# A change to a kernel

A Trainium2 kernel in raw Bass. Each change is traced through the code before it is run; then its result is given, and at the end why.

## The inputs

The reference program's inputs, by name, type and shape:

~~~text
x: float32 [1250, 512]
src: int32 [40000]
dst: int32 [40000]
edge_attr_128: float32 [40000, 128]
edge_weight: float32 [40000]
L0_gnn_wc: float32 [512, 512]
L0_gnn_wn: float32 [512, 512]
L0_gnn_bias: float32 [512]
L1_gnn_Wq: float32 [2, 512, 512]
L1_gnn_bq: float32 [2, 512]
L1_gnn_Wk: float32 [2, 512, 512]
L1_gnn_Wv: float32 [2, 512, 512]
L1_gnn_Wo: float32 [2, 512, 512]
L1_gnn_bo: float32 [2, 512]
L1_gnn_W1: float32 [2, 256, 512]
L1_gnn_b1: float32 [2, 256]
L1_gnn_W2: float32 [2, 512, 256]
L1_gnn_b2: float32 [2, 512]
L1_gnn_g1: float32 [2, 512]
L1_gnn_beta1: float32 [2, 512]
L1_gnn_g2: float32 [2, 512]
L1_gnn_beta2: float32 [2, 512]
L1_gnn_ln_g: float32 [512]
L1_gnn_ln_b: float32 [512]
L2_gnn_W: float32 [512, 512]
L2_gnn_b: float32 [512]
L3_gnn_W_edge: float32 [128, 512]
L3_gnn_b_edge: float32 [512]
L3_gnn_eps: float32 []
L3_gnn_W1: float32 [512, 1024]
L3_gnn_b1: float32 [1024]
L3_gnn_g1: float32 [1024]
L3_gnn_be1: float32 [1024]
L3_gnn_W2: float32 [1024, 512]
L3_gnn_b2: float32 [512]
L3_gnn_g2: float32 [512]
L3_gnn_be2: float32 [512]
L3_gnn_gA: float32 [512]
L3_gnn_bA: float32 [512]
L3_gnn_M1: float32 [512, 1024]
L3_gnn_M2: float32 [1024, 512]
L3_gnn_gB: float32 [512]
L3_gnn_bB: float32 [512]
~~~

## The kernel

This version passes the check below. Parts that the changes do not touch are left out, as marked.

~~~python
import collections
import concourse.bass as bass
from concourse import mybir
F32 = mybir.dt.float32
F32R = mybir.dt.float32r
F16 = mybir.dt.float16
BF16 = mybir.dt.bfloat16
I32 = mybir.dt.int32
U32 = mybir.dt.uint32
U16 = mybir.dt.uint16
ALU = mybir.AluOpType
ACT = mybir.ActivationFunctionType
AX = mybir.AxisListType.X
P = 128
N = 1250
D = 512
E = 40000
NB = -(-N // P)
NP = NB * P
KC = D // P
EC = 320
EP = E // EC
assert EP * EC == E and EP <= P
GT = 4
GE = GT * P
# ... lines 26 to 30 left out
NG = (E + NB * (GE - 1)) // GE
NT = NG * GT
NPAIR = NG + 2 * NB
NTX = NT + GT
assert NT <= 512 and NG % 4 == 0
H = 8
DH = D // H
HP = H // 2
FF = 256
LAYERS = 2
ED = 128
# ... lines 42 to 47 left out
class Steps:
    def __init__(self, nc, eng, sem):
        self.sem, self.eng, self.n = nc.alloc_semaphore(sem) if isinstance(sem, str) else sem, eng, 0
# ... lines 51 to 56 left out
class Region:
    times = collections.Counter()
    def __init__(self, nc, start, end):
        self.nc, self.at, self.end = nc, start, end
    def take(self, name, shape, dt):
        size = {F32: 4, F32R: 4, I32: 4, U32: 4, F16: 2, BF16: 2, U16: 2}[dt]
        for n in shape[1:]:
            size *= n
        Region.times[name] += 1
        again = f"_{Region.times[name]}" if Region.times[name] > 1 else ""
        t = self.nc.alloc_sbuf_tensor_at(name + again, shape, dt, offset=self.at)
        self.at += -(-size // 32) * 32
        assert self.at <= self.end, (name, self.at, self.end)
        return t
class Norm:
# ... lines 72 to 76 left out
    def stats(self, dve, me, b, *rows):
        for j, piece in enumerate(rows):
            me.mark(dve.bn_stats(self.pieces[:, b, j, :], piece))
        dve.wait_ge(me.sem, me.n)
        me.mark(dve.bn_aggr(self.mean_var[:, b, :], self.pieces[:, b, 0:len(rows), :]))
    def variance(self, dve, me, ready, first=0, end=None):
        dve.wait_ge(me.sem, me.n)
        dve.tensor_scalar(self.var[:, first:end], self.mean_var[:, first:end, 1], EPS, None, ALU.add).then_inc(ready, 1)
    def invert(self, dve, me, first=0, end=None):
        me.then(dve.reciprocal(self.dev[:, first:end], self.dev[:, first:end]))
    def affine(self, dve, me, b, rows, gain, shift):
        me.then(dve.scalar_tensor_tensor(rows, rows, self.mean_var[:, b, 0:1], gain, ALU.subtract, ALU.mult))
        return dve.scalar_tensor_tensor(rows, rows, self.dev[:, b:b + 1], shift, ALU.mult, ALU.add)
    def apply(self, dve, b, rows):
        return dve.tensor_scalar(rows, rows, self.mean_var[:, b, 0:1], self.dev[:, b:b + 1], ALU.subtract, ALU.mult)
def gate(eng, sem, value, passed):
    eng.wait_ge(sem, value)
    eng.sem_inc(passed, 1)
# ... lines 95 to 130 left out
PE_COLS = 168
PARTS = 5
SHOTS, UPDATE = 9, 4
def updates_to(column):
# ... lines 135 to 144 stand in the diff
        if n % 8 == 0 and i:
            pool.wait_ge(scattered[u], 128 * i)
        pool.indirect_dma_start(
            out=slots_dram, out_offset=bass.IndirectOffsetOnAxis(ap=edge_pos[:, c:c + 1], axis=0),
            in_=rec[:, c, :], in_offset=None, bounds_check=slots - 1, oob_is_err=False).then_inc(scattered[u], 16)
def sort_edges(nc, k, a):
    S = nc.alloc_semaphore
# ... lines 152 to 162 left out
    r = Region(nc, k.beta_end, k.acc_end)
# ... lines 164 to 175 left out
    slot_row, slot_tile, pos3 = r.take("slot_row", [P, EC], F32), r.take("slot_tile", [P, EC], F32), r.take("pos3", [P, EC], U32)
    ew_high, ew_low = r.take("ew_high", [P, EC], F32R), r.take("ew_low", [P, EC], F32R)
    rings = Region(nc, k.beta_end, k.beta_end + 4 * 512 * CLEARED)
    row_hot = rings.take("row_hot", [P, SHOTS, NT], F32R)
    col_hot = rings.take("col_hot", [P, SHOTS, P], BF16)
    col_part = rings.take("col_part", [P, SHOTS, PARTS, P], F32R)
# ... lines 182 to 204 left out
    with nc.Block() as block:
        T, THROUGH, AHEAD, M, PAIRS, FROM = range(6)
# ... lines 207 to 232 left out
        def _(pool):
            constants(pool, k, made)
            pool.iota(k.rec[:, :, 3], pattern=[[1, EC]], base=0, channel_multiplier=0,
                      allow_small_or_imprecise_dtypes=True).then_inc(id_made, 1)
            pool.wait_ge(id_made, 1)
            pool.wait_ge(columns_made, 1)
            pool.tensor_scalar(k.rec[:, :, 3], k.rec[:, :, 3], id_col[:, 1:2], None, ALU.add).then_inc(id_made, 1)
            pool.wait_ge(w_high_made, 1)
            pool.tensor_tensor(ew_low[:], ew_s[:], ew_high[:].bitcast(F32), ALU.subtract).then_inc(w_low_made, 1)
            pool.wait_ge(id_made, 2)
            pool.wait_ge(rec_copied, 2)
            pool.wait_ge(pos_ready, 1)
            pool.wait_ge(prefilled, 16)
            scatter_edges(pool, PE_COLS, pos3, k.rec, k.slots3_dram, P * NT, scattered)
            for u in range(2):
                pool.wait_ge(scattered[u], 16 * len([n for n in range(EC - PE_COLS) if n // 8 % 2 == u]))
            pool.wait_ge(placed, 1)
            pool.memset(acc_c[:, CLEARED - BY_DVE_LAST - BY_POOL:CLEARED - BY_DVE_LAST, :], 0.0)
        @block.vector
        def _(dve):
# ... lines 253 to 315 left out
            assert terms == NK3
# ... lines 317 to 324 left out
            def column(c):
                u = c % SHOTS
                if c >= SHOTS:
                    dve.wait_ge(cols_weighted, c - SHOTS + 1)
                dve.tensor_scalar(col_hot[0:EP, u, :], k.row128[0:EP, :], slot_row[0:EP, c:c + 1], None, ALU.is_equal).then_inc(cols_hot, 1)
                if c >= SHOTS:
                    dve.wait_ge(tile_placed, updates_to(c - SHOTS))
# ... lines 332 to 338 left out
            for c in range(SHOTS):
                column(c)
# ... lines 341 to 356 left out
            me.then(dve.tensor_reduce(group, reached[:], axis=AX, op=ALU.add))
            me.then(dve.tensor_tensor(group, group, k.part_of[:, 0:1], ALU.add))
            me.then(dve.tensor_scalar(of_pair[:, 0:1], group, float(NG), float(GT), ALU.min, ALU.mult))
            me.then(dve.tensor_scalar(group, group, float(NG), None, ALU.min))
# ... lines 361 to 386 left out
            me.then(dve.tensor_scalar(k.blk_f[:], k.groups_row[0:1, 0:NG], first_group[0:1, 1:2], None, ALU.is_ge))
            for b in range(2, NB):
                me.then(dve.scalar_tensor_tensor(k.blk_f[:], k.groups_row[0:1, 0:NG], first_group[0:1, b:b + 1], k.blk_f[:], ALU.is_ge, ALU.add))
# ... lines 390 to 393 left out
            for c in range(SHOTS, PE_COLS):
                column(c)
                n = dense_behind(c - DVE_BEHIND)
                if n is not None and NB <= n < 2 * NB:
# ... lines 398 to 421 left out
        def _(pe):
# ... lines 423 to 452 left out
            for n in range(FIRST_DENSE - 1):
                dense(n)
            sum_terms(0, 8)
            dense(FIRST_DENSE - 1)
            sum_terms(8, NK3).then_inc(pos_summed, 1)
            pe.wait_ge(pos_ready, 1)
            for c in range(PE_COLS):
                u = c % SHOTS
# ... lines 461 to 467 left out
                if n is not None and n < 2 * NB:
# ... lines 469 to 479 left out
        def _(act):
# ... lines 481 to 490 left out
            for n in range(FIRST_DENSE):
# ... lines 492 to 495 left out
            for c in range(PE_COLS):
                u = c % SHOTS
                act.wait_ge(cols_hot, c + 1)
                if c >= SHOTS:
                    act.wait_ge(tile_placed, updates_to(c - SHOTS))
# ... lines 501 to 503 left out
                if c >= ACT_BEHIND:
                    n = dense_behind(c - ACT_BEHIND)
                    if n is not None and n < NB:
# ... lines 507 to 511 left out
            for q, (part, to) in enumerate(zip(MOVED, (k.src_idx, k.slot_dst, k.id_idx))):
                act.wait_ge(merged, q + 1)
                act.copy(to[:], slots[:, :, part])
def edge_matrices(nc, k):
    S = nc.alloc_semaphore
# ... lines 517 to 524 left out
    with nc.Block() as block:
        @block.vector
        def _(dve):
            held = dve.alloc_register("pair_word")
            def load(turn):
                dve.reg_load(held, words[0:1, bass.ds(turn, 1)])
            def word_held():
                return dve.snap(held, min_val=0, max_val=2 ** 31 - 1)
            def group_at(word, shift):
                return ((word >> shift) & 127).with_bounds(min_val=0, max_val=NG), ((word >> shift + 7) & 3).with_bounds(min_val=0, max_val=2)
            def build(g, u, group, third):
                tile0, col = dve.snap(group * GT), dve.snap(third * C3)
                def of_tiles(values):
                    return values[:, bass.ds(tile0, GT)].unsqueeze(1).to_broadcast([P, P, GT])
                dve.tensor_tensor(hot_dst[:, u], k.row_of_each[:], of_tiles(k.slot3_dst), ALU.is_equal).then_inc(hots_built, 1)
                for j in range(GT):
# ... lines 541 to 543 left out
                    last = dve.tensor_scalar(hot_src[:, u, j, 0:C3], k.node_row[:, bass.ds(col, C3)], k.slot3_src[:, bass.ds(tile0 + j, 1)], None, ALU.is_equal)
                last.then_inc(hots_built, 1)
            def add(g, u, block_of, third, following=None):
                to = dve.snap(block_of * NP + third * C3)
                dve.wait_ge(added, g * 2 + 4)
                for c, acc in enumerate((acc_c, acc_a)):
                    dve.wait_ge(chunk_done, g * 2 + c + 5)
                    rows = acc[:, bass.ds(to, C3)]
                    dve.tensor_tensor(rows, k.bank[:, 2 * u + c, 0:C3], rows, ALU.add).then_inc(added, 1)
                    if c == 0 and following is not None:
                        load(following)
            def add_first(g, word):
                add(g, 0, (word >> 27).with_bounds(min_val=0, max_val=NB - 1), ((word >> 25) & 3).with_bounds(min_val=0, max_val=2))
            def add_second(g, word, following=None):
                add(g, 1, ((word >> 9) & 15).with_bounds(min_val=0, max_val=NB - 1), ((word >> 7) & 3).with_bounds(min_val=0, max_val=2), following)
            dve.sem_inc(added, 4)
            load(NPAIR // 2)
            build(0, 0, *group_at(word_held(), 0))
            load(0)
# ... lines 563 to 573 left out
        def _(act):
            with act.Fori(0, NPAIR // 2) as i:
                for u in range(2):
                    g = i * 2 + u
                    act.wait_ge(chunk_done, g * 2 + 2)
                    tile0 = act.value_load(k.tile0[0:1, bass.ds(g, 1)], min_val=0, max_val=NT)
                    act.wait_ge(hots_built, g * 2 + 1)
                    for j in range(GT):
                        for q in range(2):
                            last = act.activation(hot_rest[:, u, j, q, :], hot_dst[:, u, :, j], ACT.Copy, scale=k.slot_w[:, 1 + q, bass.ds(tile0 + j, 1)])
                    last.then_inc(weighted, 1)
        @block.tensor
        def _(pe):
            pe.sem_inc(chunk_done, 4)
            with pe.Fori(0, NPAIR // 2) as i:
                for u in range(2):
                    g = i * 2 + u
                    pe.wait_ge(hots_built, g * 2 + 2)
                    for c in range(2):
                        pe.wait_ge(added, g * 2 + c + 1)
                        for j in range(GT):
                            m = pe.matmul(k.bank[:, 2 * u + c, 0:C3], (hot_dst, hot_first)[c][:, u, :, j], hot_src[:, u, j, 0:C3],
                                          start=(j == 0), stop=(c == 0 and j == GT - 1))
                        if c:
                            pe.wait_ge(weighted, g + 1)
                            for j in range(GT):
                                for q in range(2):
                                    m = pe.matmul(k.bank[:, 2 * u + c, 0:C3], hot_rest[:, u, j, q, :], hot_src[:, u, j, 0:C3],
                                                  start=False, stop=(j == GT - 1 and q == 1))
                        m.then_inc(chunk_done, 1)
class Features:
    def __init__(self, nc, k, a):
# ... lines 606 to 640 stand in the diff
    x1t_done, x1t_copied, ids_made = S("x1t_transposed"), S("x1t_copied"), S("ids_made")
    counts_above, logs_made, logs_masked = S("counts_above"), S("logs_made"), S("logs_masked")
    GAMMAS, COUNTED = 6, 2
    ROWS = 3
    at_turned, at_copied, at_stored, deg_summed = S("at_turned"), S("at_copied"), [S(f"at_stored{u}") for u in range(ROWS)], S("deg_summed")
    at_rows = Region(nc, k.acc_end, ARENA_END).take("at_rows", [P, ROWS, NP], F32)
    r = Region(nc, k.acc_end - 4 * NB * NP, k.tail - 4 * KC * NP)
# ... lines 648 to 662 stand in the diff
                if s >= 2:
                    pe.wait_ge(at_copied, s - 1)
                for b in range(NB):
                    t = pe.transpose(k.bank[:, 4 * (s % 2) + b // 4, b % 4 * P:(b % 4 + 1) * P], k.acc_a[:, b, s * P:(s + 1) * P], k.ident[:])
# ... lines 667 to 690 left out
        def _(act):
            for s in range(NB):
                act.wait_ge(at_turned, s + 1)
                if s >= ROWS:
                    act.wait_ge(at_stored[s % ROWS], 16 * (s // ROWS))
                act.copy(at_rows[:, s % ROWS, 0:2 * 512].rearrange("p (b n) -> p b n", n=512), k.bank[:, 4 * (s % 2):4 * (s % 2) + 2, :])
                act.copy(at_rows[:, s % ROWS, 2 * 512:NP], k.bank[:, 4 * (s % 2) + 2, 0:NP - 2 * 512]).then_inc(at_copied, 1)
            for s in range(NB):
                act.wait_ge(counts_above, s + 1)
                act.activation(above[:, s % 2, :], above[:, s % 2, :], ACT.Ln).then_inc(logs_made, 1)
            act.wait_ge(var_ready, 1)
            act.sqrt(norm.dev[:], norm.var[:]).then_inc(dev_ready, 1)
            for b in range(NB):
                act.wait_ge(x1t_done, b + 1)
                act.copy(k.x1t[:, :, b * P:(b + 1) * P], k.bank[:, b % 4, :].rearrange("p (c n) -> p c n", c=KC)).then_inc(x1t_copied, 1)
        @block.vector
        def _(dve):
            me = Steps(nc, dve, "layer0_dve")
            dve.tensor_reduce(k.deg[:], k.acc_a[:], axis=AX, op=ALU.add).then_inc(deg_summed, 1)
            id_part = k.id_idx[:].bitcast(I32)
# ... lines 711 to 719 left out
            dve.tensor_copy(k.id_idx[:], number[:, 2, :]).then_inc(ids_made, 1)
            dve.wait_ge(ids_made, 1)
            dve.wait_ge(at_turned, NB)
            dve.wait_ge(deg_summed, 1)
            dve.tensor_reduce(of_source[:], k.acc_c[:].rearrange("p b n -> p n b"), axis=AX, op=ALU.add).then_inc(sources_summed, 1)
# ... lines 725 to 755 left out
        def _(sp):
            for s in range(NB):
                sp.wait_ge(at_copied, s + 1)
                sp.dma_start(k.at_dram[:, :, s, :].rearrange("b p n -> p b n"),
                             at_rows[:, s % ROWS, :].rearrange("p (b n) -> p b n", n=P)).then_inc(at_stored[s % ROWS], 16)
            for b in range(NB):
                sp.wait_ge(x1_ready, b + 1)
                sp.dma_start(k.x1_dram[b * P:(b + 1) * P, :], y[:, b, :]).then_inc(x1_stored, 16)
            sp.wait_ge(x1_stored, 16 * NB)
def exact(pe, to, left, right, chunks, arrive=None):
# ... lines 766 to 768 left out
        pe.matmul(to, left(0, c), right(0, c), start=(n == 0), stop=False)
        pe.matmul(to, left(0, c), right(1, c), start=False, stop=False)
        m = pe.matmul(to, left(1, c), right(0, c), start=False, stop=(n == len(chunks) - 1))
    return m
def turned(pe, k, bank, rows, j, n):
    for o in range(n):
        t = pe.transpose(k.bank[:, bank, o * P:(o + 1) * P], rows[:, o, j * P:(j + 1) * P], k.ident[:])
# ... lines 776 to 778 left out
def project(nc, k, a, l, at):
    S = at.sem
# ... lines 781 to 786 left out
    split, saved = S("qk_split"), S("qk_saved")
    r = Region(nc, at.temps, k.tail - 4 * KC * NP)
# ... lines 789 to 791 left out
    assert r_rows_a == at.wq_at
    rows_a = at.wq_rows
    w_a = Region(nc, at.wq_at + 4 * KC * D, k.tail - 4 * KC * NP).take("wqkv_a", [P, 2, KC, D], F32R)
# ... lines 795 to 798 left out
    rows, w_in = (rows_a, rows_b, rows_a), (w_b, w_a, w_a)
    at.tiles(at.temps, r_rows_a)
    with nc.Block() as block:
        @block.sync
        def _(sp):
            if l == 0:
                at.load_w(sp, rows_a, 0)
            at.load_w(sp, rows_b, 1)
            row = 0
            for v, n in ((a.L1_gnn_bq, KC), (a.L1_gnn_bo, KC), (a.L1_gnn_g1, KC), (a.L1_gnn_beta1, KC), (a.L1_gnn_b1, FF // P),
                         (a.L1_gnn_b2, KC), (a.L1_gnn_g2, KC), (a.L1_gnn_beta2, KC)):
                sp.dma_start(at.vec_rows[row:row + n, :], v[bass.ds(l, 1), :].rearrange("l (c p) -> (l c) p", p=P)).then_inc(v_loaded, 16)
                row += n
            sp.wait_ge(w_turned, KC)
            at.load_w(sp, rows_a, 2)
            for n in range(2 * HP):
                sp.wait_ge(split, n + 1)
                sp.dma_start(k.qk_dram[2 * (n // HP), n % HP], high[:, n % 2, :].bitcast(F32)).then_inc(saved, 16)
                sp.dma_start(k.qk_dram[2 * (n // HP) + 1, n % HP], low[:, n % 2, :].bitcast(F32)).then_inc(saved, 16)
                sp.wait_ge(saved, 32 * (n + 1))
            sp.wait_ge(w_turned, 3 * KC)
            at.load_tiles(sp, 0)
        @block.tensor
        def _(pe):
            def turn(j):
                pe.wait_ge(w_loaded[j], 16)
                for c in range(KC):
# ... lines 826 to 828 left out
                    turned(pe, k, n % 2, rows[j], c, KC).then_inc(w_turned, 1)
            turn(0)
            turn(1)
# ... lines 832 to 845 left out
            turn(2)
# ... lines 847 to 885 left out
        def _(dve):
# ... lines 887 to 902 left out
            for n in range(2 * HP):
                dve.wait_ge(q_copied if n < HP else k_copied, 3 * (n % HP) + 3)
                if n >= 2:
                    dve.wait_ge(saved, 32 * (n - 1))
# ... lines 907 to 917 left out
SCORES = 3 * THIRD
HALF = NB // 2
# ... lines 920 to 928 left out
def attend(nc, k, a, l, at, features):
    S = at.sem
# ... lines 931 to 936 left out
    AHEAD = 3
    p = r.take("p", [P, AHEAD, NP], F32)
    p_high = r.take("pt_high", [P, 3, HALF, 2 * P], F32R)
    p_low = Region(nc, at.low_tiles_end, k.tail - 4 * KC * NP).take("pt_low", [P, 3, HALF, 2 * P], F32R)
# ... lines 941 to 947 stand in the diff
    steps = BLOCKS + 2
    def thirds(rows):
        return rows[:, 0:SCORES].rearrange("p (c n) -> p c n", n=THIRD)
    UNITS = 2
    def unit(i):
        return flat[:, (4 + i % UNITS * 2) * 512:(4 + i % UNITS * 2) * 512 + HALF * P]
    def batch_rows(m):
        h, at0 = m // HALF, m % HALF * 2 * P
# ... lines 956 to 958 left out
    spread_all = Region(nc, at.val_start + 4 * NB * P, at.temps).take("inv_spread", [P, HP, NB, P], F32)
    def spread_inv(pair):
        return spread_all[:, pair, :, :]
# ... lines 962 to 968 stand in the diff
                if h >= 2:
                    sp.wait_ge(scored, place["scores", (h - 1) * NB - 1] + 1)
                at.load_tiles(sp, h)
            sp.wait_ge(half_done, 2 * HALF * (H - 1))
            at.load_wo(sp, 0)
        @block.tensor
        def _(pe):
# ... lines 976 to 996 left out
            def turn(n, u):
# ... lines 998 to 1002 left out
                for j in range(HALF):
                    t = pe.transpose(unit(i)[:, j * P:(j + 1) * P], p[:, n % AHEAD, (u * HALF + j) * P:(u * HALF + j + 1) * P], k.ident[:])
                t.then_inc(turned, 1)
            def values(m, u):
                h = m // HALF
# ... lines 1008 to 1011 left out
                for j in range(HALF):
                    v, slot = at.val[:, h, u * HALF + j, :], (2 * m + u) % 3
                    pe.matmul(to, v, p_high[:, slot, j, :], start=(u == 0 and j == 0), stop=False)
                    x = pe.matmul(to, v, p_low[:, slot, j, :], start=False, stop=(u == 1 and j == HALF - 1))
                x.then_inc(half_done, 1)
            following = iter(plan)
            for item in range(AHEAD):
                scores(next(following)[1])
            for n in range(steps):
                if n < BLOCKS:
                    turn(n, 0)
                if n + AHEAD < BLOCKS:
                    kind, i = next(following)
                    if kind == "spread":
                        spread(i)
                        kind, i = next(following)
                if n >= 2:
                    values((n - 2) // 2, n % 2)
                if n < BLOCKS:
                    turn(n, 1)
# ... lines 1032 to 1035 left out
        def _(act):
            def exp(n):
# ... lines 1038 to 1040 left out
                rows = p[:, n % AHEAD, 0:SCORES]
                act.activation(rows, rows, ACT.Exp, bias=bound[:, n % 4:n % 4 + 1], scale=-1.0,
# ... lines 1043 to 1067 left out
        def _(dve):
            me = Steps(nc, dve, at.sem("attend_dve"))
            def take(n):
                i = place["scores", n]
                dve.wait_ge(scored, i + 1)
                if n >= AHEAD:
                    dve.wait_ge(turned, 2 * (n - AHEAD) + 2)
                dve.tensor_tensor_reduce(out=thirds(p[:, n % AHEAD, :]), in0=k.bank[:, 0:3, 0:THIRD], in1=thirds(k.log_counts[:, n % NB, :]),
                                         scale=-1.0, scalar=-NEVER / 2, op0=ALU.add, op1=ALU.min, accum_out=bound[:, n % 4:n % 4 + 1]).then_inc(taken, 1)
# ... lines 1077 to 1081 left out
            def add(m):
                dve.wait_ge(rest_copied, m + 1)
                v0, _, rows, columns = batch_rows(m)
                dve.tensor_tensor(rows, k.bank[v0:v0 + DH, 3, columns], rest[v0:v0 + DH, :], ALU.add).then_inc(batch_added, 1)
# ... lines 1086 to 1090 left out
            def divide(pair):
                dve.wait_ge(batch_added, 2 * HALF * (pair + 1))
                i = place["spread", pair]
                dve.wait_ge(scored, i + 1)
                rows = at.agg[:, pair, :]
                dve.tensor_tensor(rows, rows, flat[:, 0:NP], ALU.mult).then_inc(taken, 1)
            dve.memset(p[:, :, SCORES:NP], 0.0).then_inc(pads_zeroed, 1)
            following = iter(plan)
            for item in range(AHEAD):
                take(next(following)[1])
            for n in range(steps):
                if n + AHEAD < BLOCKS:
                    kind, i = next(following)
                    if kind == "spread":
                        divide(i)
                        kind, i = next(following)
# ... lines 1107 to 1110 left out
                if n < BLOCKS:
                    low_part(n, 1)
                if n > 1 and n % (2 * NB) == 1:
                    invert(n // (2 * NB) - 1)
# ... lines 1115 to 1121 stand in the diff
    var_ready, dev_ready, x_ready = S("bn_var_ready"), S("bn_dev_ready"), S("bn_x_ready")
    r = Region(nc, at.wo_rows_end, at.wq_at)
    wo = r.take("wo_in", [P, KC, D], F32)
    w1 = r.take("w1_in", [P, KC, FF], F32)
    w2 = r.take("w2_in", [P, FF // P, D], F32)
    norm = Norm(nc, r, "bn", KC)
    scale, shift = r.take("bn_scale", [P, KC], F32), r.take("bn_shift", [P, KC], F32)
# ... lines 1129 to 1140 stand in the diff
                at.load_wo(sp, j)
            if following:
                following.load_w(sp, following.wq_rows, 0)
        @block.tensor
        def _(pe):
            def turn(first, end):
                for n, (j, c, o, to) in list(enumerate(turns))[first:end]:
# ... lines 1148 to 1151 left out
                    turned(pe, k, n % 2, rows[j], c, o).then_inc(w_turned, 1)
            def product(w, x, inputs, outputs, done, free, arrive=None, others=None):
                for n in range(3 * outputs):
                    o, c = n // 3, WIDE[n % 3]
                    if others and n == OTHERS:
                        turn(*others)
# ... lines 1158 to 1165 left out
            turn(0, KC)
# ... lines 1167 to 1174 left out
        def _(act):
            def copies(first, end):
                for n, (j, c, o, to) in list(enumerate(turns))[first:end]:
                    act.wait_ge(w_turned, n + 1)
                    act.copy(to, k.bank[:, n % 2, 0:o * P]).then_inc(w_copied, 1)
            def root(turn, o):
                act.wait_ge(var_ready, turn * KC + o + 1)
                act.sqrt(norm.dev[:, o:o + 1], norm.var[:, o:o + 1]).then_inc(dev_ready, 1)
            copies(0, KC)
            for o in range(KC):
                root(0, o)
                if o == 0:
                    copies(KC, len(turns))
            for n in range(3 * FP):
                act.wait_ge(h_done, n + 1)
                c = WIDE[n % 3]
                act.activation(hid[:, n // 3, c:c + C3], k.bank[:, 2 + n % 4, 0:C3], ACT.Relu,
                               bias=at.vec[:, at.B1 + n // 3:at.B1 + n // 3 + 1]).then_inc(h_copied, 1)
            for o in range(KC):
                root(1, o)
        @block.vector
        def _(dve):
            me = Steps(nc, dve, at.sem("finish_dve"))
            def add_and_norm(done, added, bias, gain, beta, turn):
                def normalise(o):
                    dve.wait_ge(dev_ready, turn * KC + o + 1)
# ... lines 1201 to 1220 left out
def layer_state(nc, k, a, l):
    at = Names()
    def sem(name):
        return nc.alloc_semaphore(f"{name}_{l}")
    at.sem, at.l = sem, l
    at.BO, at.G1, at.BETA1, at.B1, at.B2, at.G2, at.BETA2, at.NV = 4, 8, 12, 16, 18, 22, 26, 30
    r = Region(nc, k.layers_start, k.tail - 4 * KC * NP)
    at.vec_rows = r.take("vec_rows", [at.NV, P], F32)
    at.vec = r.take("vec", [P, at.NV], F32)
    at.bq = r.take("bq8", [P, KC], F32)
    at.agg = Region(nc, r.at, k.tail).take("agg_t", [P, HP, NP], F32)
    at.agg_end = r.at + 4 * HP * NP
    at.val_start = r.at + 4 * NP
    r = Region(nc, at.val_start, k.tail - 4 * KC * NP)
    at.val = r.take("val", [P, H, NB, P], F32R)
    at.temps = r.at
    by_parity = at.val[:].rearrange("p (h u) b n -> p h u b n", u=2)
    at.val_high = lambda u: by_parity[:, :, u, :, u * DH:(u + 1) * DH]
    at.val_low = lambda u: by_parity[:, :, u, :, (1 - u) * DH:(2 - u) * DH]
    at.loaded = [[sem(f"tile{u}{j}_loaded") for j in range(6)] for u in range(2)]
    def tiles(start, low_start):
        r = Region(nc, start, low_start)
        at.keys, at.queries = r.take("keys", [P, 2, NP], F32R), r.take("queries", [P, 2, NP], F32R)
        at.tiles_end, at.low_tiles_start = r.at, low_start
        r = Region(nc, low_start, k.tail - 4 * KC * NP)
        at.queries_low = r.take("queries_low", [P, 2, NP], F32R)
        at.low_tiles_end = r.at
    def load_tiles(sp, h):
        u, pair = h % 2, h // 2
        rows = slice(DH * u, DH * (u + 1))
        for j, (to, kind) in enumerate(((at.keys[0:DH, u, :], 2), (at.keys[DH:P, u, :], 3),
                                        (at.queries[0:DH, u, :], 0), (at.queries[DH:P, u, :], 0),
                                        (at.queries_low[0:DH, u, :], 1), (at.queries_low[DH:P, u, :], 1))):
            sp.dma_start(to.bitcast(F32), k.qk_dram[kind, pair, rows, :]).then_inc(at.loaded[u][j], 16)
    at.tiles, at.load_tiles = tiles, load_tiles
    at.wo_loaded = [sem(f"wo12_loaded{j}") for j in range(3)]
    def wo_rows(start):
        r = Region(nc, at.agg_end, start)
        small = [r.take(f"wo12_rows{j}", [P, n, m], F32) for j, n, m in ((1, FF // P, D), (2, KC, FF))]
        r = Region(nc, start, k.tail - 4 * KC * NP)
        at.wo_rows = [r.take("wo12_rows0", [P, KC, D], F32)] + small
        at.wo_rows_end = r.at
    def load_wo(sp, j):
        w = (a.L1_gnn_Wo, a.L1_gnn_W1, a.L1_gnn_W2)[j]
        sp.dma_start(at.wo_rows[j][:], w[bass.ds(at.l, 1), :, :].rearrange("l (o p) i -> p (l o) i", p=P)).then_inc(at.wo_loaded[j], 16)
    at.wo_rows_at, at.load_wo = wo_rows, load_wo
    at.wq_at = at.temps + 2 * 4 * 2 * NP + 2 * 4 * KC * NP
    at.wq_rows = Region(nc, at.wq_at, k.tail - 4 * KC * NP).take("wqkv_rows_a", [P, KC, D], F32)
    at.w_loaded = [sem(f"wqkv_loaded{j}") for j in range(3)]
    def load_w(sp, rows, j):
        w = (a.L1_gnn_Wq, a.L1_gnn_Wk, a.L1_gnn_Wv)[j]
        sp.dma_start(rows[:], w[bass.ds(l, 1), :, :].rearrange("l (o p) i -> p (l o) i", p=P)).then_inc(at.w_loaded[j], 16)
    at.load_w = load_w
    return at
def layer1(nc, k, a, features):
    states = [layer_state(nc, k, a, l) for l in range(LAYERS)]
# ... lines 1277 to 1283 stand in the diff
    S = nc.alloc_semaphore
    m.w_loaded, m.eps_loaded, m.got_e = S("we_loaded"), S("eps_loaded"), [S(f"got_e{u}") for u in range(ERING)]
    m.w_split, m.one_set, m.eps_added = S("we_split"), S("one_set"), S("eps_added")
    r = Region(nc, k.tail - 4 * KC * NP, k.tail)
    m.ea = r.take("edge_got", [P, ERING, GT, ED], F32)
    m.we = r.take("w_edge", [ED, D], F32)
    m.w_high, m.w_low = r.take("w_edge_high", [ED, D], F32R), r.take("w_edge_low", [ED, D], F32R)
    m.minus_r = r.take("minus_ident_r", [P, P], F32R)
    m.one, m.one_eps = r.take("one", [P, 1], F32), r.take("one_eps", [P, 1], F32)
    m.features = k.features_dram.rearrange("g p n -> (g p) n")
    def load(sp, g, r):
        sp.dma_start(m.ea[:, r].rearrange("p j n -> p (j n)"),
                     m.features[bass.ds(g * P, P), :]).then_inc(m.got_e[r], 16)
    m.load = load
    return m
def layer2(nc, k, a, messages):
    S = nc.alloc_semaphore
# ... lines 1301 to 1310 left out
    r = Region(nc, k.x3_end, k.tail - 4 * KC * NP)
# ... lines 1312 to 1323 left out
    r = Region(nc, k.tail, ARENA_END)
    raw, weights = r.take("at_raw", [P, TILES, NB, P], F32), r.take("at", [P, TILES, 2, NB, P], F32R)
    h_high = r.take("h_high", [P, NB, D], F32R)
    with nc.Block() as block:
        @block.sync
        def _(sp):
# ... lines 1330 to 1343 left out
            for b in range(NB):
                if b >= TILES:
                    sp.wait_ge(at_low_made, b - TILES + 1)
                if b == 4:
                    for r in range(ERING):
                        messages.load(sp, r, r)
# ... lines 1350 to 1355 left out
        def _(pool):
            pool.wait_ge(rows_loaded[0], 16)
            for b in range(NB):
                for n, (first, _) in enumerate(BATCHES):
                    if b == first:
                        pool.wait_ge(x1_loaded[n], 16)
                pool.tensor_tensor(x[:, b, :], x[:, b, :], shift[:], ALU.add).then_inc(x1b_ready, 1)
            pool.wait_ge(rows_loaded[2], 16)
            for b in range(NB):
                pool.wait_ge(x2_ready, b + 1)
                pool.tensor_tensor(x[:, b, :], z[:, b, :], bias[:], ALU.add).then_inc(x2b_ready, 1)
            pool.wait_ge(rows_loaded[3], 16)
            for b in range(NB):
                pool.wait_ge(x3_ready, b + 1)
                pool.tensor_tensor(z[:, b, :], x[:, b, :], b_edge[:], ALU.add).then_inc(table_ready, 1)
# ... lines 1371 to 1514 left out
XRING = 4
# ... lines 1516 to 1520 left out
def edge_messages(nc, k, a, messages):
    S = nc.alloc_semaphore
# ... lines 1523 to 1525 left out
    hot_ready, summed, agg_added, apart = S("hot_ready"), S("msgs_summed"), S("agg_added"), S("rows_apart")
    r = Region(nc, k.agg_end, k.tail - 4 * KC * NP)
# ... lines 1528 to 1536 left out
    with nc.Block() as block:
        @block.sync
        def _(sp):
            for g in range(ERING, ERING + NG % ERING):
                sp.wait_ge(turned_e, g - ERING + 1)
                messages.load(sp, g, g % ERING)
            with sp.Fori(0, (NG - ERING) // ERING) as i:
                for v in range(ERING):
                    g = NG % ERING + ERING + v
                    sp.wait_ge(turned_e, i * ERING + g - ERING + 1)
                    messages.load(sp, i * ERING + g, g % ERING)
        @block.gpsimd
        def _(pool):
            for g in range(NG):
                for j in range(GT):
                    t = g * GT + j
                    if g >= XRING:
                        pool.wait_ge(added_x, 2 * GT + t - XRING * GT + 1)
                    pool.indirect_dma_start(out=xg[:, g % XRING, j, :], out_offset=None, in_=k.table_dram,
                                            in_offset=bass.IndirectOffsetOnAxis(ap=k.src_idx[:, t:t + 1], axis=0)).then_inc(got_x[g % XRING], 16)
        @block.tensor
        def _(pe):
            def turn(g, v):
# ... lines 1560 to 1609 left out
        def _(act):
# ... lines 1611 to 1620 left out
            def apart_from(g, u, j):
                act.activation(distance[:, u, j, :], k.row128f[:], ACT.Abs, bias=k.slot_dst[:, bass.ds(g * GT + j, 1)], scale=-1.0).then_inc(apart, 1)
            def relu(i, u, first=False, last=False, rest=None):
# ... lines 1624 to 1626 left out
                for j in range(GT):
                    act.wait_ge(added_x, g * GT + 2 * GT + j + 1)
                    act.activation(whole[:] if is_whole(u, j) else high[:, u, j, :], msg[:, j, :], ACT.Relu).then_inc(relu_done, 1)
                    if j == 0:
                        act.wait_ge(apart, g * GT + GT)
# ... lines 1632 to 1656 left out
        def _(dve):
# ... lines 1658 to 1662 left out
            def add_sum(g, u):
# ... lines 1664 to 1666 left out
                rows = agg[:, bass.ds(to, D)]
                dve.tensor_tensor(rows, k.bank[:, 6 + u, :], rows, ALU.add).then_inc(agg_added, 1)
            def group(g, u, r, got, pairs, first=False, sums=True):
                dve.wait_ge(got_x[r], got * (16 * GT))
# ... lines 1671 to 1699 left out
    S = nc.alloc_semaphore
# ... lines 1701 to 1716 left out
    for n, (_, end) in enumerate(BATCHES):
# ... lines 1718 to 1723 left out
        def _(sp):
            for c in range(KC):
                sp.dma_start(raw[:, c, :], a.L3_gnn_W1[c * P:(c + 1) * P, :]).then_inc(w_loaded[c], 16)
            for j, v in enumerate((a.L3_gnn_g1, a.L3_gnn_be1)):
                sp.dma_start(vec_rows[2 * KC * j:2 * KC * (j + 1), :], v.rearrange("(c p) -> c p", p=P)).then_inc(vec_loaded, 16)
            sp.dma_start(bias[:], row_of(a.L3_gnn_b1)).then_inc(bias_loaded, 16)
        @block.gpsimd
        def _(pool):
            for c in (0, 2):
                pool.wait_ge(w_high, c + 1)
                pool.tensor_tensor(w[:, 1, c, :], raw[:, c, :], w[:, 0, c, :].bitcast(F32), ALU.subtract).then_inc(w_low[0], 1)
# ... lines 1735 to 1768 left out
        def _(act):
            for b in range(NB):
                if b >= 2 and b % 2 == 0:
                    c = b // 2 - 1
                    act.wait_ge(w_loaded[c], 16)
                    act.copy(w[:, 0, c, :], raw[:, c, :]).then_inc(w_high, 1)
                act.wait_ge(h_turned, b + 1)
                act.copy(k.wide_t[:, b, 0, 0:KC, :], k.bank[:, b % 4, :].rearrange("p (c n) -> p c n", c=KC)).then_inc(h_high, 1)
            for n, (batch, c) in enumerate(turns):
                first, end = BATCHES[batch]
                if c == 0:
                    act.wait_ge(var_ready, batch + 1)
                    act.sqrt(norm.dev[:, first:end], norm.var[:, first:end]).then_inc(dev_ready, 1)
                act.wait_ge(turned_z, n + 1)
                if n >= 2:
                    act.wait_ge(gelu_low, n - 1)
                wide_of = (end - first) * P
                act.activation(gelu[:, n % 2, 0:wide_of], k.bank[:, n % 4, 0:wide_of], ACT.Gelu, bias=vec[:, 2 * KC + c:2 * KC + c + 1], scale=vec[:, c:c + 1])
                act.activation(k.wide_t[:, first:end, 0, c, :], k.bank[:, n % 4, 0:wide_of].rearrange("p (b n) -> p b n", n=P), ACT.Gelu,
                               bias=vec[:, 2 * KC + c:2 * KC + c + 1], scale=vec[:, c:c + 1]).then_inc(gelu_high, 1)
# ... lines 1789 to 1834 left out
def finish_model(nc, k, a, out):
    S = nc.alloc_semaphore
# ... lines 1837 to 1854 left out
    rows_at = r.at
    rows = [r.take(f"row32_{j}", [P, D], F32) for j in range(3)]
    r.at = rows_at + 4 * (NB - 8) * 2 * KC * P
# ... lines 1858 to 1894 left out
    with nc.Block() as block:
        @block.sync
        def _(sp):
            def load(to, matrix, j, sem):
                sp.dma_start(to[:, 2 * j:2 * j + 2, :], matrix[2 * j * P:2 * (j + 1) * P, :].rearrange("(c p) n -> p c n", p=P)).then_inc(sem, 16)
            for j in range(KC):
                load(raw, a.L3_gnn_W2, j, w_loaded[j])
            for row, v in zip(rows, (a.L3_gnn_b2, a.L3_gnn_g2, a.L3_gnn_be2)):
# ... lines 1903 to 1912 left out
            for j in range(KC):
                load(m2_raw, a.L3_gnn_M2, j, m2_loaded[j])
# ... lines 1915 to 1923 left out
        def _(pool):
            for b in range(NB):
                if b == 4:
                    for c in range(KC):
                        pool.wait_ge(m1_high, c + 1)
                        pool.tensor_tensor(m1[:, 1, c, :], m1_raw[:, c, :], m1[:, 0, c, :].bitcast(F32), ALU.subtract).then_inc(m1_low, 1)
                pool.wait_ge(gelu_done[0], b + 1)
                pool.tensor_tensor(y[:, b, :], y[:, b, :], k.x3[:, b, :], ALU.add).then_inc(x3_added[0], 1)
            for j in range(KC):
                pool.wait_ge(m2_high, j + 1)
                pool.tensor_tensor(w[:, 1, 2 * j:2 * j + 2, :], m2_raw[:, 2 * j:2 * j + 2, :], w[:, 0, 2 * j:2 * j + 2, :].bitcast(F32), ALU.subtract).then_inc(m2_low, 1)
            pool.wait_ge(last_rows_loaded, 32)
            for b in range(NB):
                pool.wait_ge(x3_added[0], b + 1)
                pool.tensor_tensor(k.x3[:, b, :], k.x3[:, b, :], shift_b[:], ALU.add).then_inc(x3_added[1], 1)
        @block.tensor
        def _(pe):
# ... lines 1941 to 1943 left out
            def turn(b):
# ... lines 1945 to 1966 left out
            for b in range(NB):
# ... lines 1968 to 1970 left out
                if b in (6, 7):
                    turn(2 * b - 12)
                    turn(2 * b - 11)
            for kind, n in order:
                if kind == "turn" and n >= 4:
                    turn(n)
# ... lines 1977 to 1989 left out
        def _(act):
# ... lines 1991 to 1997 left out
            for kind, n in order:
# ... lines 1999 to 2014 left out
                elif kind == "turn":
# ... lines 2016 to 2040 left out
        def _(dve):
            me = Steps(nc, dve, "finish_model_dve")
            def first_norm(which, span, step):
                first, end = span
                norm, banks = norms[which][0], (tuple(range(8)), last_banks)[which]
                for b in range(first, end):
                    dve.wait_ge(done[which], b + 1)
                    dve.tensor_tensor(y[:, b, :], k.bank[:, banks[b % 8], :], y[:, b, :] if which else rows[0][:], ALU.add).then_inc(added[which], 1)
# ... lines 2049 to 2053 left out
                for b in range(first, end):
                    if which:
                        dve.wait_ge(x3_added[1], b + 1)
                    gain, shift = (gain_b[:], k.x3[:, b, :]) if which else (rows[1][:], rows[2][:])
# ... lines 2058 to 2076 left out
            dve.wait_ge(rows_loaded, 16 * len(rows))
            for kind, n in order:
# ... lines 2079 to 2082 left out
                elif kind == "turn":
# ... lines 2084 to 2101 left out
def program(nc, a, out):
# ... lines 2103 to 2108 left out
    k.features_dram = nc.dram_tensor("features_dram", (NG, P, GT * ED), F32).ap()
# ... lines 2110 to 2115 left out
    k.blk = r.take("blk", [1, NG], I32)
    k.slot_dst = r.take("slot_dst", [P, NT], F32)
    k.src_idx = r.take("src_idx", [P, NT], U32)
    k.deg = r.take("deg", [P, NB], F32)
    k.deg_end = k.late_start = r.at
    k.id_idx = r.take("id_idx", [P, NT], U32)
    k.layers_start = r.at
    k.before = r.take("before", [P, P], F32)
# ... lines 2124 to 2133 left out
    k.rec_at = r.at
# ... lines 2135 to 2139 left out
    k.tile0, k.words, k.blk_f = r.take("tile0", [1, NPAIR], I32), r.take("words", [1, NPAIR // 2 + 1, 2], U16), r.take("blk_f", [1, NG], F32)
    k.beta_end = r.at
# ... lines 2142 to 2144 left out
    k.tail = ARENA_END - 2 * 2 * NB * NP
    r = Region(nc, k.tail, ARENA_END)
    k.log_counts = r.take("log_counts", [P, NB, NP], F32)
    k.x1t = nc.alloc_sbuf_tensor_at("x1t", [P, KC, NP], F32, offset=k.tail - 4 * KC * NP)
    used = nc.snapshot_sems()
    features = Features(nc, k, a)
# ... lines 2151 to 2157 stand in the diff
    nc.clear_and_free_semaphores(nc.allocated_since(used))
    nc.all_engine_barrier()
    r = Region(nc, k.late_start, ARENA_END)
# ... lines 2161 to 2172 left out
_INS = ["x", "src", "dst", "edge_attr_128", "edge_weight", "L0_gnn_wc", "L0_gnn_wn", "L0_gnn_bias",
# ... lines 2174 to 2192 left out
~~~

## The check

Each version is built for the chip and then run in the instruction-level simulator with its race detector on. The run must end, and the outputs must be finite and agree with the reference within bounds. A version can fail by a data race, a semaphore race, a deadlock, NaN or inf, wrong values, a read of memory that it has not written, or a refusal by the build. The simulator fills memory that was never written with NaN and refuses most reads of bytes that still belong to an earlier tile.

## Change 1, to the kernel above

~~~diff
--- before.py
+++ after.py
@@ -135,10 +135,11 @@
     return column // UPDATE + 1
 DENSE, FIRST_DENSE = 3, 4
 def dense_behind(column):
-    if column < SHOTS:
-        return FIRST_DENSE + column
-    n = FIRST_DENSE + SHOTS - 1 + (column - SHOTS + 1) // 4
-    return n if (column - SHOTS + 1) % 4 == 0 and n <= 2 * NB else None
+    early, apart = SHOTS - 1, 7
+    if column <= early:
+        return FIRST_DENSE + column // 3 if column % 3 == 2 else None
+    n = FIRST_DENSE + early // 3 + (column - early) // apart
+    return n if (column - early) % apart == 0 and n <= 2 * NB else None
 def scatter_edges(pool, first, edge_pos, rec, slots_dram, slots, scattered):
     for n, c in enumerate(range(first, EC)):
         i, u = n // 16, n // 8 % 2
@@ -606,35 +607,36 @@
         S = nc.alloc_semaphore
         self.k, self.a = k, a
         self.staged, self.passed = S("ids_staged"), S("features_passed")
-        self.got, self.saved = [S(f"features_got{u}") for u in range(2)], S("features_saved")
-    def places(self, r, where, groups):
-        self.ids = r.take("ids" + where, [P, groups * GT], U32)
-        self.rows = r.take("feature_rows" + where, [P, 2, GT * ED], F32)
-    def gather(self, pool, first, groups, turn, l=None):
+        self.got, self.saved = [S(f"features_got{u}") for u in range(FRING)], [S(f"features_saved{u}") for u in range(FRING)]
+    def places(self, nc, ids_at, rows_at):
+        self.ids = ids_at.take("ids", [P, LAYER_GROUPS * GT], U32)
+        self.rows = rows_at.take("feature_rows", [P, FRING, GT * ED], F32)
+    def gather(self, pool, l):
         k, ids, rows = self.k, self.ids, self.rows
-        def of(n, a_layer):
-            return n if l is None else l * a_layer + n
+        first, ahead = l * LAYER_GROUPS, FRING // 2
+        end = first + LAYER_GROUPS
         def load(g):
             for j in range(GT):
-                pool.indirect_dma_start(out=rows[:, g % 2, j * ED:(j + 1) * ED], out_offset=None, in_=self.a.edge_attr_128,
-                                        in_offset=bass.IndirectOffsetOnAxis(ap=ids[:, (g - first) * GT + j:(g - first) * GT + j + 1], axis=0)).then_inc(self.got[g % 2], 16)
-        pool.tensor_copy(ids[:], k.id_idx[:, bass.ds(of(first * GT, LAYER_GROUPS * GT), groups * GT)]).then_inc(self.staged, 1)
-        gate(pool, self.staged, of(turn, 2), self.passed)
-        load(first)
-        for g in range(first, first + groups):
-            u = g % 2
-            if g > first:
-                gate(pool, self.saved, of(16 * g, 16 * LAYER_GROUPS), self.passed)
-            if g + 1 < first + groups:
-                load(g + 1)
-            gate(pool, self.got[u], of(16 * GT * (g // 2 + 1), 16 * GT * LAYER_GROUPS // 2), self.passed)
-            pool.dma_start(k.features_dram[bass.ds(of(g, LAYER_GROUPS), 1), :, :].rearrange("g p n -> (g p) n"), rows[:, u, :]).then_inc(self.saved, 16)
-        gate(pool, self.saved, of(16 * (first + groups), 16 * LAYER_GROUPS), self.passed)
-LAYER_GROUPS = 40
-ATTEND_GROUPS = 32
-FIRST_GROUPS = NG - LAYERS * LAYER_GROUPS
-assert FIRST_GROUPS % 2 == 0 and LAYER_GROUPS % 2 == 0 and ATTEND_GROUPS % 2 == 0
-def layer0(nc, k, features):
+                t = (g - first) * GT + j
+                pool.indirect_dma_start(out=rows[:, g % FRING, j * ED:(j + 1) * ED], out_offset=None, in_=self.a.edge_attr_128,
+                                        in_offset=bass.IndirectOffsetOnAxis(ap=ids[:, t:t + 1], axis=0)).then_inc(self.got[g % FRING], 16)
+        pool.tensor_copy(ids[:], k.id_idx[:, first * GT:end * GT]).then_inc(self.staged, 1)
+        gate(pool, self.staged, l + 1, self.passed)
+        for g in range(first, first + ahead):
+            load(g)
+        for g in range(first, end):
+            if g + ahead < end:
+                if g + ahead >= first + FRING:
+                    gate(pool, self.saved[(g + ahead) % FRING], 16 * ((g + ahead) // FRING), self.passed)
+                load(g + ahead)
+            gate(pool, self.got[g % FRING], 16 * GT * (g // FRING + 1), self.passed)
+            pool.dma_start(k.features_dram[g, :, :], rows[:, g % FRING, :]).then_inc(self.saved[g % FRING], 16)
+        for u in range(FRING):
+            gate(pool, self.saved[u], 16 * end // FRING, self.passed)
+LAYER_GROUPS = NG // LAYERS
+FRING = 4
+assert LAYERS * LAYER_GROUPS == NG and LAYER_GROUPS % FRING == 0
+def layer0(nc, k):
     S = nc.alloc_semaphore
     gamma_done, y_done, sources_summed, sources_counted = S("gamma_done"), S("y0_done"), S("sources_summed"), S("sources_counted")
     var_ready, dev_ready, x1_ready, x1_stored = S("var0_ready"), S("dev0_ready"), S("x1_ready"), S("x1_stored")
@@ -648,15 +650,10 @@
     inv = r.take("inv0", [P, NB], F32)
     norm = Norm(nc, r, "norm0", NB)
     of_source, above = r.take("of_source", [P, NP], F32), r.take("counts_above", [P, 2, NP], F32)
-    features.places(Region(nc, k.rec_at, k.beta_end), "0", FIRST_GROUPS)
     r = Region(nc, ARENA_END - 4 * 3 * NP, ARENA_END)
     dst_part, bits, number = r.take("dst_part", [P, NT], I32), r.take("part_bits", [P, 4, NT], I32), r.take("part_numbers", [P, 3, NT], F32)
     y = k.alpha
     with nc.Block() as block:
-        @block.gpsimd
-        def _(pool):
-            pool.wait_ge(ids_made, 1)
-            features.gather(pool, 0, FIRST_GROUPS, 1)
         @block.tensor
         def _(pe):
             for s in range(NB):
@@ -941,7 +938,7 @@
     rest = r.take("pv_rest", [P, 2 * P], F32)
     bound = r.take("bound", [P, 4], F32)
     sums, inv = r.take("sums", [P, 2, NB, 2], F32), r.take("inv_s", [P, 2, NB, 2], F32)
-    features.places(r, "1", ATTEND_GROUPS)
+    features.places(nc, Region(nc, at.low_tiles_end + 4 * 3 * HALF * 2 * P, k.tail - 4 * KC * NP), r)
     flat = k.bank[:].rearrange("p b n -> p (b n)")
     plan = score_plan()
     place = {item: i for i, item in enumerate(plan)}
@@ -962,7 +959,7 @@
     with nc.Block() as block:
         @block.gpsimd
         def _(pool):
-            features.gather(pool, FIRST_GROUPS, ATTEND_GROUPS, 2, l)
+            features.gather(pool, l)
         @block.sync
         def _(sp):
             for h in range(1, H):
@@ -1115,7 +1112,7 @@
                 if n + AHEAD < BLOCKS:
                     take(i)
             divide(HP - 1)
-def finish_layer(nc, k, a, l, at, features, following):
+def finish_layer(nc, k, a, l, at, following):
     S = at.sem
     w_loaded, rows, w_turned, w_copied = at.wo_loaded, at.wo_rows, S("wo12_turned"), S("wo12_copied")
     o_done, o_added, f_done, f_added, h_done, h_copied = S("o_done"), S("o_added"), S("f_done"), S("f_added"), S("h_done"), S("h_copied")
@@ -1129,12 +1126,8 @@
     hid = r.take("hidden", [P, FF // P, NP], F32)
     FP = FF // P
     OTHERS = 4
-    features.places(r, "2", LAYER_GROUPS - ATTEND_GROUPS)
     turns = [(0, c, KC, wo[:, c, :]) for c in range(KC)] + [(1, c, FP, w1[:, c, :]) for c in range(KC)] + [(2, c, KC, w2[:, c, :]) for c in range(FP)]
     with nc.Block() as block:
-        @block.gpsimd
-        def _(pool):
-            features.gather(pool, FIRST_GROUPS + ATTEND_GROUPS, LAYER_GROUPS - ATTEND_GROUPS, 3, l)
         @block.sync
         def _(sp):
             for j in (1, 2):
@@ -1277,7 +1270,7 @@
     for l, at in enumerate(states):
         project(nc, k, a, l, at)
         attend(nc, k, a, l, at, features)
-        finish_layer(nc, k, a, l, at, features, states[l + 1] if l + 1 < LAYERS else None)
+        finish_layer(nc, k, a, l, at, states[l + 1] if l + 1 < LAYERS else None)
 ERING = 4
 def message_weights(nc, k):
     m = Names()
@@ -2151,7 +2144,7 @@
     used_by_edges = nc.snapshot_sems()
     sort_edges(nc, k, a)
     edge_matrices(nc, k)
-    layer0(nc, k, features)
+    layer0(nc, k)
     nc.clear_and_free_semaphores(nc.allocated_since(used_by_edges))
     nc.all_engine_barrier()
     layer1(nc, k, a, features)
~~~

### Trace

1. The diff, hunk by hunk.
   - `dense_behind`: changes which columns of the placing loop carry a dense step n. PE, ACT and DVE read it.
   - `Features.__init__`: `got` and `saved` become lists of FRING=4 semaphores.
   - `places`: `ids` is U32 [P, 176], `rows` is [P, 4, 512] F32, in two separate regions.
   - `gather`: 44 groups per layer, loads two groups ahead, a ring of four slots.
   - Constants: NB=10, NP=1280, NG=45110//512=88, NT=352, LAYER_GROUPS=44, FRING=4. The assert holds: 2*44=88 and 44%4=0.
   - `layer0`: its pool block, its `places` and its parameter go.
   - `attend`: `places` takes an extra region; pool calls `gather(pool, l)`.
   - `finish_layer`: its `places`, pool block and parameter go. Both call sites are updated.

2. `dense_behind` by hand, with `early`=8 and `apart`=7. Columns 2, 5, 8 give 4, 5, 6. Column 15 gives 7, 22 gives 8, 36 gives 10, 99 gives 19, 106 gives 20. Each n from 4 to 20 appears once. PE does 0 to 3 before its loop (`range(FIRST_DENSE - 1)`, then `dense(FIRST_DENSE - 1)`) and runs 4 to 19 inside it under `n < 2 * NB`. All lie below PE_COLS=168.

3. Does a consumer miss an n? ACT guards with `c >= ACT_BEHIND`, so column argument 0 is its first; n=4 to 9 come at arguments 2 to 29. DVE starts at c=SHOTS=9 and takes n from 10 to 19, at arguments 36 to 99. In the old map n=10 sat at argument 6. A negative argument can give a number, e.g. -1 gives 4+(-1)=3, but DVE's `NB <= n` drops it. The lags are in left-out lines; every n is reached if they are at most 61.

4. Can the sparser spacing form a cycle? DENSE is 3, so dense(7) at PE column 15 presumably needs n=4 evacuated by ACT at 2+ACT_BEHIND. ACT may run to c with only `updates_to(c - 9)` placed. In the old order dense(7) came at PE column 3, with n=4 taken at ACT_BEHIND. The column distance was 3 and is now 13. Across the handover, dense(13) at column 57 needs n=10 at 36+DVE_BEHIND: distance 21, formerly 6 (columns 12 and 6). Distances to the third predecessor grow everywhere beyond the start. At the start dense(4), (5), (6) need 1, 2, 3, which ACT handles in `for n in range(FIRST_DENSE)` before its columns. No cycle appears. The waits inside `dense` are left out.

5. Who writes the ids? DVE writes `k.id_idx` in `layer0` with `.then_inc(ids_made, 1)` and waits for it itself. After `layer0` there is `nc.all_engine_barrier()`, then `layer1`. So the removed `pool.wait_ge(ids_made, 1)` is covered for the moved read. `k.id_idx` lies below `k.layers_start`, outside every layer region, and survives to l=1. The slices are columns 0:176 and 176:352, matching the 176 columns of `ids`. The copy is U32 to U32 in SBUF on Pool, with values below 40000, exact even through fp32.

6. `gather` at l=0. `staged` reaches 1 and is gated at 1 before any load reads `ids`; the Trainium skill (GPSIMD Engine Reference) demands a wait for such dependences across Q7 cores. load(0) and load(1) go out. g=0: 2 >= 4 is false, load(2); gate got[0] at 64*(0+1)=64, filled by four gathers of 16; store 0. g=1: load(3), gate got[1] at 64, store 1. g=2: 4 >= 4, gate saved[0] at 16*(4//4)=16, so store 0 has landed before load(4) overwrites slot 0. g=3: saved[1] at 16.

7. Middle trip g=21: load(23), slot 3. Stores 3, 7, 11, 15, 19 are five, and 16*(23//4)=80. got[1] is waited at 64*(21//4+1)=384: groups 1, 5, 9, 13, 17, 21 are six of 64. Last trips: g=41 loads 43 after saved[3] reaches 16*10=160 (stores 3 to 39, ten). g=42 and g=43 load nothing. The final gates use `16 * end // FRING`=176, eleven stores per slot, correct.

8. l=1: first=44, 44%4=0, so slots continue. load(44) to load(47) have no saved gate, but the final gates of l=0 reached 176 on every slot. load(48) waits saved[0] at 16*12=192: stores 0 to 44 step 4 are twelve. got[0] for g=44 waits 64*12=768, consistent. `staged` is waited at 2. The last value is 352=22*16. All 88 groups of `features_dram` are written before `messages.load` reads them.

9. Can a partial count satisfy a wait? Each saved semaphore has one store in flight: store g+4 follows load(g+4), which follows the gate on store g. For got, all four gathers of one slot are waited at the full sum, and the next four come later. The skill's DMA page warns about two in-flight DMAs sharing one semaphore where the wait is for the first only; here no wait asks for fewer than all outstanding on its semaphore. Clean.

10. DMA operands: `k.features_dram[g, :, :]` is [128, 512] and `rows[:, g % FRING, :]` is [128, 512]. A gather writes [128, 128] at j*128. DRAM and SBUF only, issued from Pool; legal.

11. Space for `rows` in `attend`. `tiles_end` is temps+20480 and `wq_at` is temps+61440. If `r` spans that gap (its line is left out), it has 40960 bytes. p is 15360, pt_high 15360, rest 1024, bound 32, sums and inv 160 each: 32096. `rows` adds 8192, giving 40288. It fits with 672 left. Adding 704 for `ids` would give 40992, which is over, so the separate place for `ids` is needed.

12. Space for `ids`. `queries_low` ends at wq_at+10240, pt_low takes 4*3*5*256=15360 bytes, and the argument adds exactly that: start wq_at+25600, end wq_at+26304. It does not touch pt_low. Does it fit below `k.tail - 4*KC*NP`? temps=layers_start+672+5120+40960, so the end is layers_start+134496. The limit is ARENA_END-71680, so layers_start must be at most ARENA_END-206176. ARENA_END and some takes are left out. With the skill's about 208 KiB usable the bound is about 6,700. Visible takes are blk 352, slot_dst, src_idx and id_idx 1408 each, deg 64: 4640, plus constants such as ident and row arrays, roughly 1300. This likely fits; 704 bytes is the only growth.

13. Do other tiles live there? `wqkv_a` ends at wq_at+8192+16384=wq_at+24576, below `ids`. `load_tiles` in attend writes keys, queries and `queries_low`, all outside. x1t starts at the region limit. `rows` lies above `tiles_end` and below `wq_at`, away from the `load_tiles(sp, 0)` started in `project`. The `saved` waits there finish its stores. `load_wo(sp, 0)` goes where `wo_rows_at` puts it, in a left-out line. finish's own region must leave room between `wo_rows_end` and `wq_at`, so rows0 must sit below that. pt_high and p share the gap too.

14. Removed blocks: `finish_layer` and `layer0` lose only pool work. Nobody printed waits on `passed`, `saved` or `staged` outside `Features`. Five more semaphores are allocated before `used_by_edges`, so the edge clear leaves them alone; the total cannot be formed.

15. Weighing: the counts, slots and shapes close. What remains open is the space for `ids`, a possible clash of the larger `rows` with the unprinted place of rows0, and the hidden dense waits. The riskiest new access is load(g+2) overwriting a slot, closed by `gate(pool, self.saved[(g + ahead) % FRING], 16 * ((g + ahead) // FRING), self.passed)`. A pass is forecast.

Verdict before the run: it passes the check (chance of passing: 87 in 100).

### Result

The version passed the check. It also gave the right result on a Trainium2 chip.

## Why change 1 passed

A near version failed with a semaphore race:

~~~text
SemaphoreRace: Pool (I-6398) waits for semaphore $106 features_saved >= 16, which can be met by Pool (I-6381) (incremented it to 16) and also by Pool (I-6396) (incremented it to 32): on hardware the wait may pass after either.
~~~

From that version to this one:

~~~diff
--- before.py
+++ after.py
@@ -608,5 +608,5 @@
         self.k, self.a = k, a
         self.staged, self.passed = S("ids_staged"), S("features_passed")
-        self.got, self.saved = [S(f"features_got{u}") for u in range(FRING)], S("features_saved")
+        self.got, self.saved = [S(f"features_got{u}") for u in range(FRING)], [S(f"features_saved{u}") for u in range(FRING)]
     def places(self, nc, ids_at, rows_at):
         self.ids = ids_at.take("ids", [P, LAYER_GROUPS * GT], U32)
@@ -627,10 +627,11 @@
         for g in range(first, end):
             if g + ahead < end:
-                if g >= ahead:
-                    gate(pool, self.saved, 16 * (g + ahead - FRING + 1), self.passed)
+                if g + ahead >= first + FRING:
+                    gate(pool, self.saved[(g + ahead) % FRING], 16 * ((g + ahead) // FRING), self.passed)
                 load(g + ahead)
             gate(pool, self.got[g % FRING], 16 * GT * (g // FRING + 1), self.passed)
-            pool.dma_start(k.features_dram[g, :, :], rows[:, g % FRING, :]).then_inc(self.saved, 16)
-        gate(pool, self.saved, 16 * end, self.passed)
+            pool.dma_start(k.features_dram[g, :, :], rows[:, g % FRING, :]).then_inc(self.saved[g % FRING], 16)
+        for u in range(FRING):
+            gate(pool, self.saved[u], 16 * end // FRING, self.passed)
 LAYER_GROUPS = NG // LAYERS
 FRING = 4
~~~

The riskiest place is `load(g + ahead)`, which reuses a row slot while stores are still in flight. At g=2 of the first layer, stores 0 and 1 have been issued, and `load(4)` will overwrite slot 0, which store 0 reads.

In the near version both stores increment one `features_saved`, and the gate asks for 16*(2+2-4+1)=16. The message says I-6398's wait for 16 can be met by I-6381 or by I-6396. These are likely stores 0 and 1, so the wait does not prove that slot 0 is free.

Here `.then_inc(self.saved[g % FRING], 16)` gives each slot its own semaphore. The gate `16 * ((g + ahead) // FRING)` asks for every store issued on that slot: 16 at g=2, 80 at g=21. The next store on a slot follows its gate, so no later increment can fill the count.

The message gives the checker's finding. The DMA skill page gives the reason for the chip: engines finish independently, and it advises one semaphore per in-flight slot.

The kernel before the change also shared one `saved`. It was protected because `of(16 * g, 16 * LAYER_GROUPS)` waited for every store issued so far before the next load.

The near version's harm on a chip is not run.

The trace in hindsight. Step 9 decided it: one store in flight per `saved` semaphore and no wait below the full outstanding count. Steps 6 to 8 supply the counts, which recount correctly: 16 at g=2, 80 at g=21, 160 at g=41, 176 at the end of the first layer, 192 for load 48, 352 at the end.

Steps 3 and 4 (lags and waits inside `dense`), 11 and 12 (region start, `ARENA_END`, a rough 1300 bytes of constants) and 13 (place of `rows0`) rested on left-out lines or estimates. The pass settles for this build that the space suffices, the dense schedule does not hang and the larger `rows` clashes with nothing the checker sees.

To carry over. When a DMA ring is deepened so that a wait targets an older store while a newer one is in flight, check that the wait counts every increment of its semaphore that is ordered neither after the wait nor after the increments it counts, as one completion semaphore per slot achieves here.
